# Stack of cross-attention, causal self-attention and feed-forward layers over 16 batches

A Trainium2 kernel in raw Bass, and a series of changes to it. Each change is traced through the code, then its result is given.

The kernel runs six layers (`L0`, `L1`, `SELF`, `CROSS`, `FFN`, `L3`) over 16 batches whose activations stay in `xs`. Python generates the stages (`st_T`, `st_Q`, `st_K` and so on) as timed events, sorts them so that neighbouring batches overlap, and appends instructions to five per-engine queues. Each instruction carries semaphore tokens to wait on, and `Ring` hands out buffer slots together with the tokens of their last readers. Queries and keys are split into high and low `f32r` parts and stacked in `Qp` and `Kp`, with rows 96 and up carrying the mask bias and the negated row maximum, so that one matmul yields shifted scores for `Exp`. Pool adds row biases, finishes layer norms and quantises the `L3` weights, and `PO.alone` makes each such instruction wait for the previous one issued that way.

## The inputs

The reference program's inputs, by name, type and shape:

~~~text
x: float32 [16, 256, 256]
ctx_1024: float32 [16, 120, 256]
mask_BxS2_if1: int32 [16, 120]
L0_xattn_Wq: float32 [256, 256]
L0_xattn_bq: float32 [256]
L0_xattn_Wk: float32 [256, 256]
L0_xattn_bk: float32 [256]
L0_xattn_Wv: float32 [256, 256]
L0_xattn_bv: float32 [256]
L0_xattn_Wo: float32 [256, 256]
L0_xattn_bo: float32 [256]
L0_xattn_ln_g: float32 [256]
L0_xattn_ln_b: float32 [256]
L1_xattn_Wq: float32 [256, 256]
L1_xattn_bq: float32 [256]
L1_xattn_Wk: float32 [256, 256]
L1_xattn_bk: float32 [256]
L1_xattn_Wv: float32 [256, 256]
L1_xattn_bv: float32 [256]
L1_xattn_Wo: float32 [256, 256]
L1_xattn_bo: float32 [256]
L1_xattn_gamma: float32 [256]
L1_xattn_beta: float32 [256]
L2_xattn_mq_w: float32 [16, 256, 16]
L2_xattn_mq_b: float32 [16, 16]
L2_xattn_mk_w: float32 [16, 256, 16]
L2_xattn_mk_b: float32 [16, 16]
L2_xattn_mv_w: float32 [16, 256, 16]
L2_xattn_mv_b: float32 [16, 16]
L2_xattn_m_proj_w: float32 [256, 256]
L2_xattn_m_proj_b: float32 [256]
L2_xattn_cq_w: float32 [16, 256, 16]
L2_xattn_cq_b: float32 [16, 16]
L2_xattn_ck_w: float32 [16, 256, 16]
L2_xattn_ck_b: float32 [16, 16]
L2_xattn_cv_w: float32 [16, 256, 16]
L2_xattn_cv_b: float32 [16, 16]
L2_xattn_c_proj_w: float32 [256, 256]
L2_xattn_c_proj_b: float32 [256]
L2_xattn_f_w1: float32 [256, 1024]
L2_xattn_f_b1: float32 [1024]
L2_xattn_f_w2: float32 [1024, 256]
L2_xattn_f_b2: float32 [256]
L2_xattn_ln1_g: float32 [256]
L2_xattn_ln1_b: float32 [256]
L2_xattn_ln2_g: float32 [256]
L2_xattn_ln2_b: float32 [256]
L2_xattn_ln3_g: float32 [256]
L2_xattn_ln3_b: float32 [256]
L3_xattn_Wq: float32 [256, 256]
L3_xattn_bq: float32 [256]
L3_xattn_Wk: float32 [256, 256]
L3_xattn_bk: float32 [256]
L3_xattn_Wv: float32 [256, 256]
L3_xattn_bv: float32 [256]
L3_xattn_Wo: float32 [256, 256]
L3_xattn_bo: float32 [256]
L3_xattn_ln_gamma: float32 [256]
L3_xattn_ln_beta: float32 [256]
~~~

## The kernel

This version passes the check below.

~~~python
import concourse.bass as bass
from concourse import mybir
from contextlib import ExitStack
B, S, D, C, NH, HD = 16, 256, 256, 120, 16, 16
GONE = -float(2.0 ** 100)
LAYERS = ["L0", "L1", "SELF", "CROSS", "FFN", "L3"]
EPS = {"L0": 1e-12, "L1": 1e-5}
class Engine:
    def __init__(self, sems):
        self.queue, self.sems, self.seen, self.before = [], sems, {}, None
    def __call__(self, fn, after=(), sig=None, by=1):
        waits = []
        for tok in after:
            if tok is not None and self.seen.get(tok[0], 0) < tok[1]:
                self.seen[tok[0]] = tok[1]
                waits.append(tok)
        tok = self.sems.bump(sig, by) if sig else None
        self.queue.append((waits, fn, sig, by))
        return tok
    def alone(self, fn, after=(), sig=None):
        self.before = self(fn, list(after) + [self.before], sig)
        return self.before
    def emit(self, e):
        for waits, fn, sig, by in self.queue:
            for name, value in waits:
                e.wait_ge(self.sems.handle[name], value)
            ins = fn(e)
            if sig:
                ins.then_inc(self.sems.handle[sig], by)
class Sems:
    def __init__(self):
        self.count, self.handle = {}, {}
    def bump(self, name, by):
        self.count[name] = self.count.get(name, 0) + by
        return (name, self.count[name])
class Ring:
    def __init__(self, n):
        self.n, self.i, self.back = n, 0, [[] for _ in range(n)]
    def take(self):
        s = self.i % self.n
        self.i += 1
        back, self.back[s] = self.back[s], None
        assert back is not None, "slot taken before its readers are known"
        return s, back
    def give(self, s, toks):
        self.back[s] = list(toks)
def program(nc, x_nat, x_t, ctx_t, mask, w_att, w_ff1, w_ff2, cols, rows, ident_d, causal_d, headsel_d, onehot_d, out):
    f32, f32r, bf16, i32 = mybir.dt.float32, mybir.dt.float32r, mybir.dt.bfloat16, mybir.dt.int32
    ALU, ACT, AX = mybir.AluOpType, mybir.ActivationFunctionType, mybir.AxisListType
    sems = Sems()
    PE, SC, VE, PO, SP = (Engine(sems) for _ in range(5))
    with ExitStack() as st:
        def sb(name, shape, dt=f32):
            return st.enter_context(nc.sbuf_tensor("s_" + name, shape, dt))
        xs = sb("xs", [128, B, 2, D])
        W = [sb(f"W{i}", [128, 2048]) for i in range(4)]
        Qp = [sb(f"Qp{i}", [128, 8, S], f32r) for i in range(2)]
        Kp = [sb(f"Kp{i}", [128, 16 * 256], f32r) for i in range(2)]
        PU = [sb(f"PU{i}", [128, 4, 256]) for i in range(6)]
        Vp = [sb(f"Vp{i}", [128, 2, NH * 32]) for i in range(2)]
        cT = [sb(f"cT{i}", [128, 2, 2 * C]) for i in range(2)]
        xT = [sb(f"xT{i}", [128, 2, S]) for i in range(2)]
        nt = [sb(f"nt{i}", [128, 2, D]) for i in range(2)]
        Qh = [sb(f"Qh{i}", [128, 2, S], f32r) for i in range(2)]
        Ql = [sb(f"Ql{i}", [128, 2, S], f32r) for i in range(2)]
        K0 = sb("K0", [128, 2 * 256])
        Kh = sb("Kh", [128, 2 * 2 * 256], f32r)
        Kl = sb("Kl", [128, 2 * 2 * 256], f32r)
        Os = [sb(f"Os{i}", [128, 2, S]) for i in range(2)]
        On = sb("On", [128, 2, D])
        oT = sb("oT", [128, 2, S])
        mi = sb("mi", [128, 2 * C], i32)
        mf = sb("mf", [128, 2 * C])
        mr = sb("mr", [1, 2 * C], f32r)
        nm = [sb(f"nm{i}", [128, 2, NH], f32r) for i in range(2)]
        mT = [sb(f"mT{i}", [16, S], f32r) for i in range(2)]
        Rc = sb("Rc", [128, 16])
        stt = sb("stt", [128, 2, 6])
        mv = sb("mv", [128, B, 2, 2])
        rs = sb("rs", [128, B, 2])
        half = sb("half", [128, 2])
        colv = sb("colv", [128, 26])
        rowv = [sb(f"rowv{i}", [128, 5, D]) for i in range(2)]
        ident = sb("ident", [128, 128])
        idb = sb("idb", [128, 128], bf16)
        caus = sb("caus", [128, 2, 128])
        cbf = sb("cbf", [128, 2, 128], bf16)
        hsel = sb("hsel", [128, 2])
        oneh = sb("oneh", [128, 16])
        ones = sb("ones", [128, 128])
        gq = sb("gq", [128, 16])
        ps = st.enter_context(nc.psum_tensor("ps", [128, 8, 512], f32))
        SA, SB, MI = Ring(2), Ring(2), Ring(2)
        rQp, rKp, rPU, rVp, rcT, rxT, rnt, rQ = Ring(2), Ring(2), Ring(6), Ring(2), Ring(2), Ring(2), Ring(2), Ring(2)
        rOs, rnm, rmT = Ring(2), Ring(2), Ring(2)
        free = {}
        def move(e, dst, src):
            return e.dma_start(dst.bitcast(f32), src.bitcast(f32))
        def bankA(i): return ps[:, i, :]
        def bankB(i): return ps[:, 2 + 2 * i:4 + 2 * i, :].rearrange("p b n -> p (b n)")
        def bankM(i): return ps[:, 6 + i, :]
        WSLOT = {"L0": 0, "L1": 1, "SELF": 2, "CROSS": 3, "F1": 0, "F2": 1, "L3": 2}
        ATT = ["L0", "L1", "SELF", "CROSS", "L3"]
        w_ready, r_ready, x_ready, stat_ready = {}, {}, {}, {}
        last_o, read_w, read_row = {}, {}, {}
        kstate = [None, None]
        Kv_of, Kp_of = {}, {}
        def wv(layer, m):
            return W[WSLOT[layer]][:, 512 * m:512 * m + 512].rearrange("p (k n) -> p k n", k=2)
        def col(layer, name, j):
            a = ATT.index(layer) if layer in ATT else None
            at = {"bq": lambda: 4 * a, "bk": lambda: 4 * a + 2}[name]()
            return colv[:, at + j:at + j + 1]
        c2 = sb("c2", [128, 24])
        def f_b1(j): return c2[:, j:j + 1]
        def ln_g(layer, j):
            at = 8 + 4 * ["SELF", "CROSS", "FFN", "L3"].index(layer)
            return c2[:, at + j:at + j + 1]
        def ln_b(layer, j):
            at = 10 + 4 * ["SELF", "CROSS", "FFN", "L3"].index(layer)
            return c2[:, at + j:at + j + 1]
        def load_w(slotname, src, after):
            w_ready[slotname] = SP(lambda e, s=WSLOT[slotname]: e.dma_start(W[s][:, :], src), after=after,
                                   sig=f"d_w{slotname}", by=16)
        def load_row(layer, after):
            i = LAYERS.index(layer)
            r_ready[layer] = SP(lambda e: e.dma_start(rowv[i % 2][:, :, :], rows[i:i + 1].to_broadcast([128, 5, D])
                                                      if False else rows[i].partition_broadcast(128)),
                                after=after, sig=f"d_row{i % 2}", by=16)
        def rowof(layer, k):
            return rowv[LAYERS.index(layer) % 2][:, k, :]
        cst = []
        for tile, src in ((ident, ident_d), (caus, causal_d), (hsel, headsel_d), (oneh, onehot_d)):
            cst.append(SP(lambda e, tile=tile, src=src: e.dma_start(tile[:], src), sig="d_cst", by=16))
        c_cst = SP(lambda e: e.dma_start(colv[:, 0:20], cols[:, 0:20]), sig="d_cst", by=16)
        c_cst = SP(lambda e: e.dma_start(c2[:, :], cols[:, 20:44]), sig="d_cst", by=16)
        load_w("L0", w_att[0], [])
        load_row("L0", [])
        for b in range(0, B, 4):
            t = SP(lambda e, b=b: e.dma_start(xs[:, b:b + 4, :, :], x_nat[:, b:b + 4, :, :]), sig=f"d_x{b // 4}", by=16)
            for k in range(4):
                x_ready[b + k] = t
            if b == 0:
                load_w("L1", w_att[1], [])
        load_row("L1", [])
        load_w("SELF", w_att[2], [])
        load_w("CROSS", w_att[3], [])
        c_idb = VE(lambda e: e.tensor_copy(idb[:, :], ident[:, :]), after=[c_cst], sig="v_cst")
        c_cbf = VE(lambda e: e.tensor_copy(cbf[:, :, :], caus[:, :, :]), after=[c_cst], sig="v_cst")
        c_half = PO.alone(lambda e: e.memset(half[:, :], -0.5), sig="p_cst")
        c_ones = PO.alone(lambda e: e.memset(ones[:, :], 1.0), sig="p_cst")
        for i in range(2):
            t = PO.alone(lambda e, i=i: e.memset(Vp[i][:, :, :], 0.0), sig="p_vp")
            t = PO.alone(lambda e, i=i: e.memset(Vp[i][:, :, :].rearrange("p j (h c) -> p (j h) c", c=32)[:, :, 16:17], 1.0),
                   after=[t], sig="p_vp")
            rVp.give(i, [t])
            t = VE(lambda e, i=i: e.memset(Qp[i][96:128, :, :].bitcast(f32), 1.0), sig="v_qp1")
            rQp.give(i, [t])
        def kv_keys(layer): return 256 if layer == "SELF" else 2 * C
        def st_T(layer, b, it):
            if layer == "L0":
                s, back = rxT.take()
                it["xT"] = s
                it["t_xT"] = SP(lambda e: e.dma_start(xT[s][:, :, :], x_t[:, b, :, :]), after=back, sig=f"d_xT{s}", by=16)
                it["src_free"] = None
                rel = [x_ready[b]]
                x_ready[b] = PO.alone(lambda e: e.tensor_tensor(xs[:, b, :, :], xs[:, b, :, :],
                                rowof(layer, 0).rearrange("p (o n) -> p o n", o=1).to_broadcast([128, 2, D]), ALU.add),
                                after=rel + [r_ready[layer]], sig="p_bo")
                read_row[layer] = x_ready[b]
                return
            if layer != "L1":
                n, back = rnt.take()
                for q in range(2):
                    t = VE(lambda e, q=q: e.tensor_scalar(nt[n][:, q, :], xs[:, b, q, :], mv[:, b, q, 0:1], rs[:, b, q:q + 1],
                                                          ALU.subtract, ALU.mult),
                           after=back + [stat_ready[b], x_ready[b]], sig="v_n")
                src, t_src, who = nt[n][:, :, :], t, n
                t_norm = t
            else:
                src, t_src, who, t_norm = xs[:, b, :, :], x_ready[b], None, None
            m, back = MI.take()
            for f in range(2):
                for q in range(2):
                    t_pe = PE(lambda e, f=f, q=q: e.transpose(bankM(m)[:, f * 256 + q * 128:f * 256 + q * 128 + 128],
                                                              src[:, q, 128 * f:128 * f + 128], ident[:, :]),
                              after=back + [t_src, c_cst], sig="pe_T" if f * q else None)
            s, back = rxT.take()
            if who is not None:
                rnt.give(who, [t_pe])
                for f in range(2):
                    t = VE(lambda e, f=f: e.tensor_scalar(xT[s][:, f, :], bankM(m)[:, f * 256:f * 256 + 256],
                                                          ln_g(layer, f), ln_b(layer, f), ALU.mult, ALU.add),
                           after=back + [t_pe], sig="v_xT")
            else:
                t = SC(lambda e: e.activation(xT[s][:, :, :].rearrange("p a n -> p (a n)"), bankM(m), ACT.Copy),
                       after=back + [t_pe], sig="a_xT")
            MI.give(m, [t])
            it["xT"], it["t_xT"] = s, t
            x_ready[b] = PO.alone(lambda e: e.tensor_tensor(xs[:, b, :, :], xs[:, b, :, :],
                            rowof(layer, 0).rearrange("p (o n) -> p o n", o=1).to_broadcast([128, 2, D]), ALU.add),
                            after=[t_norm or t_pe, x_ready[b], r_ready[layer]], sig="p_bo")
            read_row[layer] = x_ready[b]
        def st_Q(layer, b, it):
            s, m_ = it["xT"], MI.take()
            m, back = m_
            for g in range(2):
                for k in range(2):
                    t = PE(lambda e, g=g, k=k: e.matmul(bankM(m)[:, g * 256:g * 256 + 256],
                                                        wv(layer, 0)[:, k, 128 * g:128 * g + 128], xT[s][:, k, :],
                                                        start=(k == 0), stop=(k == 1)),
                           after=back + [it["t_xT"], w_ready[layer]], sig="pe_Q" if g * k else None)
            it["xT_free"] = [t]
            if layer != "SELF":
                rxT.give(s, [t])
            r, back = rQ.take()
            for g in range(2):
                th = SC(lambda e, g=g: e.activation(Qh[r][:, g, :], bankM(m)[:, g * 256:g * 256 + 256], ACT.Identity,
                                                    bias=col(layer, "bq", g)), after=back + [t, c_cst], sig="a_Qh")
            for g in range(2):
                tl = VE(lambda e, g=g: e.scalar_tensor_tensor(Ql[r][:, g, :], bankM(m)[:, g * 256:g * 256 + 256],
                                                              col(layer, "bq", g), Qh[r][:, g, :].bitcast(f32),
                                                              ALU.add, ALU.subtract), after=back + [th], sig="v_Ql")
            MI.give(m, [tl])
            qs, back = rQp.take()
            v = Qp[qs][:, :, :].rearrange("p (g a) n -> p g a n", a=4)
            for part, (src, ts) in enumerate(((Qh, th), (Qh, th), (Ql, tl))):
                for a in range(4):
                    td = SP(lambda e, src=src, part=part, a=a: move(e, v[32 * part:32 * part + 32, :, a, :],
                                                                     src[r][32 * a:32 * a + 32, :, :]),
                            after=back + [ts], sig=f"d_Qp{qs}", by=16)
            rQ.give(r, [td])
            it["Qp"], it["t_Qp"] = qs, td
        def k_const(layer, ks, back):
            n = kv_keys(layer)
            key = (n, layer == "L0")
            if kstate[ks] == key:
                return []
            kstate[ks] = key
            return [PO.alone(lambda e: e.tensor_copy(Kp[ks][96:128, 0:16 * n].rearrange("p (h n) -> p h n", n=n),
                                               oneh[96:128, :].rearrange("p (h o) -> p h o", o=1).to_broadcast([32, 16, n])),
                       after=back + [c_cst], sig="p_kc")]
        def st_K(layer, b, it):
            if layer != "SELF" and b % 2:
                it["Kp"], it["t_Kp"] = Kp_of[layer, b - 1]
                return
            n = kv_keys(layer)
            if layer == "SELF":
                s, src, t_src = it["xT"], xT[it["xT"]], it["t_xT"]
            else:
                s, back = rcT.take()
                src = cT[s]
                t_src = SP(lambda e: e.dma_start(cT[s][:, :, :], ctx_t[:, b // 2, :, :]), after=back, sig=f"d_cT{s}", by=16)
                it["cT"], it["t_cT"] = s, t_src
            if layer == "L0":
                tm = SP(lambda e: e.dma_start(mi[:, :], mask[b // 2].partition_broadcast(128)),
                        after=free.get("mi", []), sig="d_mi", by=16)
                t1 = VE(lambda e: e.tensor_scalar(mf[:, :], mi[:, :], 0.0, None, ALU.not_equal),
                        after=[tm] + free.get("mf", []), sig="v_mf")
                t2 = VE(lambda e: e.tensor_scalar(mr[:, :], mi[0:1, :], 0.0, GONE, ALU.is_equal, ALU.mult),
                        after=[tm] + free.get("mr", []), sig="v_mf")
                free["mi"] = [t2]
            m, back = MI.take()
            for g in range(2):
                for k in range(2):
                    t = PE(lambda e, g=g, k=k: e.matmul(bankM(m)[:, g * 256:g * 256 + n],
                                                        wv(layer, 1)[:, k, 128 * g:128 * g + 128], src[:, k, 0:n],
                                                        start=(k == 0), stop=(k == 1)),
                           after=back + [t_src, w_ready[layer]], sig="pe_K" if g * k else None)
            it["k_pe"] = t
            for g in range(2):
                if layer == "L0":
                    t0 = VE(lambda e, g=g: e.scalar_tensor_tensor(K0[:, g * n:g * n + n], bankM(m)[:, g * 256:g * 256 + n],
                                                                  col(layer, "bk", g), mf[:, 0:n], ALU.add, ALU.mult),
                            after=free.get("K0", []) + [t, t1], sig="v_K0")
                else:
                    t0 = VE(lambda e, g=g: e.tensor_scalar(K0[:, g * n:g * n + n], bankM(m)[:, g * 256:g * 256 + n],
                                                           col(layer, "bk", g), None, ALU.add),
                            after=free.get("K0", []) + [t], sig="v_K0")
            MI.give(m, [t0])
            if layer == "L0":
                free["mf"] = [t0]
            v0 = K0[:, 0:2 * n].rearrange("p (g n) -> p g n", g=2)
            vh = Kh[:, 0:4 * n].rearrange("p (g c n) -> p g c n", g=2, c=2)
            vl = Kl[:, 0:4 * n].rearrange("p (g c n) -> p g c n", g=2, c=2)
            for c in range(2):
                th = SC(lambda e, c=c: e.activation(vh[:, :, c, :], v0, ACT.Copy, scale=hsel[:, c:c + 1]),
                        after=free.get("Kh", []) + [t0, c_cst], sig="a_Kh")
            for c in range(2):
                tl = VE(lambda e, c=c: e.scalar_tensor_tensor(vl[:, :, c, :], v0, hsel[:, c:c + 1],
                                                              vh[:, :, c, :].bitcast(f32), ALU.mult, ALU.subtract),
                        after=free.get("Kh", []) + [th], sig="v_Kl")
            free["K0"] = [tl]
            ks, back = rKp.take()
            tc = k_const(layer, ks, back)
            dst = Kp[ks][:, 0:16 * n].rearrange("p (g a r) -> p g a r", g=2, a=4)
            sh = Kh[:, 0:4 * n].rearrange("p (g r) -> p g r", g=2)
            sl = Kl[:, 0:4 * n].rearrange("p (g r) -> p g r", g=2)
            for part, (sv, ts) in enumerate(((sh, th), (sl, tl), (sh, th))):
                for a in range(4):
                    td = SP(lambda e, sv=sv, part=part, a=a: move(e, dst[32 * part:32 * part + 32, :, a, :],
                                                                   sv[32 * a:32 * a + 32, :, :]),
                            after=back + [ts], sig=f"d_Kp{ks}", by=16)
            if layer == "L0":
                td = SP(lambda e: move(e, Kp[ks][96:97, 0:16 * n].rearrange("p (h n) -> p h n", n=n),
                                              mr[0:1, :].rearrange("p (o n) -> p o n", o=1).to_broadcast([1, 16, n])),
                        after=back + tc + [t2], sig=f"d_Kp{ks}", by=16)
                free["mr"] = [td]
            free["Kh"] = [td]
            it["Kp"], it["t_Kp"] = ks, [td] + tc
            Kp_of[layer, b] = (ks, it["t_Kp"])
            Kv_of[layer, b, "src"] = (s, src, t_src)
        def st_V(layer, b, it):
            if layer != "SELF" and b % 2:
                it["Vp"], it["t_Vp"] = Kv_of[layer, b - 1, "V"]
                return
            s, src, t_src = Kv_of[layer, b, "src"]
            p = 128 if layer == "SELF" else C
            m, back = MI.take()
            for j in range(2):
                for k in range(2):
                    t = PE(lambda e, j=j, k=k: e.matmul(bankM(m)[0:p, j * 256:j * 256 + 256], src[:, k, p * j:p * j + p],
                                                        wv(layer, 2)[:, k, :], start=(k == 0), stop=(k == 1)),
                           after=back + [t_src, w_ready[layer]], sig="pe_V" if j * k else None)
            if layer == "SELF":
                rxT.give(s, it["xT_free"] + [it["k_pe"], t])
            else:
                rcT.give(s, [it["k_pe"], t])
            vs, back = rVp.take()
            for j in range(2):
                tv = VE(lambda e, j=j: e.tensor_tensor(Vp[vs][0:p, j, :].rearrange("p (h c) -> p h c", c=32)[:, :, 0:16],
                                                       bankM(m)[0:p, j * 256:j * 256 + 256].rearrange("p (h c) -> p h c", c=16),
                                                       rowof(layer, 3)[0:p].rearrange("p (h c) -> p h c", c=16), ALU.add),
                        after=back + [t, r_ready[layer]], sig="v_V")
            MI.give(m, [tv])
            it["Vp"], it["t_Vp"] = vs, tv
            Kv_of[layer, b, "V"] = (vs, tv)
        def kview(layer, ks):
            n = kv_keys(layer)
            return Kp[ks][:, 0:16 * n].rearrange("p (h n) -> p h n", n=n)
        def st_A(layer, b, it, k):
            qs, ks = it["Qp"], it["Kp"]
            kv = kview(layer, ks)
            need = [it["t_Qp"]] + it["t_Kp"]
            if k == 0:
                it["nm"], it["nm_back"] = rnm.take()
            a, back = SA.take()
            nmt = nm[it["nm"]]
            if layer != "SELF":
                q, quad = k // 4, k % 4
                for u in range(2):
                    t = 2 * quad + u
                    tp = PE(lambda e, t=t, u=u: e.matmul(bankA(a)[:, 240 * u:240 * u + 240].rearrange("p (h n) -> p h n", h=2),
                                                         Qp[qs][0:97, t, 128 * q:128 * q + 128],
                                                         kv[0:97, 2 * t:2 * t + 2, C * (b % 2):C * (b % 2) + C],
                                                         start=True, stop=True),
                            after=back + need, sig="pe_A" if u else None)
                o, i_ = nmt[:, q, 4 * quad:4 * quad + 4], bankA(a)[:, 0:480].rearrange("p (h n) -> p h n", h=4)
            elif k < 4:
                PE(lambda e: e.matmul(bankA(a), idb[:, :], cbf[:, 0:1, :].to_broadcast([128, 4, 128]), start=True, stop=False),
                   after=back + [c_idb, c_cbf])
                for u in range(2):
                    t = 2 * k + u
                    tp = PE(lambda e, t=t, u=u: e.matmul(bankA(a)[:, 256 * u:256 * u + 256].rearrange("p (h n) -> p h n", h=2),
                                                         Qp[qs][0:97, t, 0:128], kv[0:97, 2 * t:2 * t + 2, 0:128],
                                                         start=False, stop=(u == 1)),
                            after=need, sig="pe_A" if u else None)
                o, i_ = nmt[:, 0, 4 * k:4 * k + 4], bankA(a).rearrange("p (h n) -> p h n", h=4)
            else:
                t = k - 4
                PE(lambda e: e.matmul(bankA(a), Qp[qs][0:97, t, 128:256],
                                      Kp[ks][0:97, 512 * t:512 * t + 512], start=True, stop=False),
                   after=back + need)
                tp = PE(lambda e: e.matmul(bankA(a).rearrange("p (h n) -> p h n", h=2)[:, :, 128:256], idb[:, :],
                                           cbf[:, 0:1, :].to_broadcast([128, 2, 128]), start=False, stop=True), sig="pe_A")
                o, i_ = nmt[:, 1, 2 * t:2 * t + 2], bankA(a).rearrange("p (h n) -> p h n", h=2)
            tv = VE(lambda e: e.tensor_reduce(o, i_, AX.X, ALU.max, negate=True), after=it["nm_back"] + [tp], sig="v_max")
            SA.give(a, [tv])
            it["t_nm"] = tv
        def st_M(layer, b, it):
            m, back = MI.take()
            for q in range(2):
                t = PE(lambda e, q=q: e.transpose(bankM(m)[0:16, 128 * q:128 * q + 128], nm[it["nm"]][:, q, :].bitcast(f32),
                                                  ident[:, :]), after=back + [it["t_nm"]], sig="pe_M" if q else None)
            rnm.give(it["nm"], [t])
            s, back = rmT.take()
            ta = SC(lambda e: e.activation(mT[s][:, :], bankM(m)[0:16, 0:256], ACT.Copy), after=back + [t], sig="a_mT")
            MI.give(m, [ta])
            td = SP(lambda e: move(e, Qp[it["Qp"]][97:113, :, :],
                                          mT[s][:, :].rearrange("p (o n) -> p o n", o=1).to_broadcast([16, 8, S])),
                    after=[ta], sig=f"d_mT{it['Qp']}", by=16)
            rmT.give(s, [td])
            it["t_mT"] = td
        def st_B(layer, b, it, k):
            qs, ks = it["Qp"], it["Kp"]
            kv = kview(layer, ks)
            s, back = SB.take()
            u, uback = rPU.take()
            need = back + [it["t_mT"]]
            kp = 128 if layer == "SELF" else C
            if layer != "SELF":
                for j in range(4):
                    h = 4 * k + j
                    tp = PE(lambda e, h=h, j=j: e.matmul(bankB(s)[0:C, 256 * j:256 * j + 256],
                                                         kv[0:113, h, C * (b % 2):C * (b % 2) + C],
                                                         Qp[qs][0:113, h // 2, :], start=True, stop=True),
                            after=need, sig="pe_B" if j == 3 else None)
            elif k % 3 < 2:
                for bank in range(2):
                    v = bankB(s)[:, 512 * bank:512 * bank + 512]
                    for j in range(2):
                        h = 8 * (k // 3) + 4 * (k % 3) + 2 * bank + j
                        PE(lambda e, h=h, j=j, v=v: e.matmul(v[:, 256 * j:256 * j + 256], kv[0:113, h, 0:128],
                                                             Qp[qs][0:113, h // 2, :], start=(j == 0), stop=False), after=need)
                    tp = PE(lambda e, v=v: e.matmul(v.rearrange("p (h n) -> p h n", h=2)[:, :, 0:128], idb[:, :],
                                                    cbf[:, 1:2, :].to_broadcast([128, 2, 128]), start=False, stop=True),
                            sig="pe_B" if bank else None)
            else:
                for bank in range(2):
                    v = bankB(s)[:, 512 * bank:512 * bank + 512]
                    PE(lambda e, v=v: e.matmul(v, idb[:, :], cbf[:, 1:2, :].to_broadcast([128, 4, 128]),
                                               start=True, stop=False), after=need)
                    for j in range(4):
                        h = 8 * (k // 3) + 4 * bank + j
                        tp = PE(lambda e, h=h, j=j, v=v: e.matmul(v[:, 128 * j:128 * j + 128], kv[0:113, h, 128:256],
                                                                  Qp[qs][0:113, h // 2, 128:256], start=False, stop=(j == 3)),
                                sig="pe_B" if bank * (j == 3) else None)
            ta = SC(lambda e: e.activation(PU[u][0:kp, :, :].rearrange("p a n -> p (a n)"), bankB(s)[0:kp, :], ACT.Exp, scale=0.25),
                    after=uback + [tp], sig="a_exp")
            SB.give(s, [ta])
            it.setdefault("P", []).append((u, ta))
            nb = 6 if layer == "SELF" else 4
            if k == nb - 1:
                rQp.give(qs, [tp])
                if layer == "SELF":
                    rKp.give(ks, [tp])
                elif b % 2:
                    rKp.give(ks, [tp])
        def st_PV(layer, b, it, hf):
            self_ = layer == "SELF"
            m, back = MI.take()
            vs, tv = it["Vp"], it["t_Vp"]
            per = 3 if self_ else 2
            units = it["P"][per * hf:per * hf + per]
            need = back + [tv] + [x[1] for x in units]
            if self_:
                for gr in range(2):
                    for j in range(4):
                        h = 8 * hf + 4 * gr + j
                        PE(lambda e, gr=gr, j=j, h=h: e.matmul(bankM(m)[32 * j:32 * j + 32, 256 * gr:256 * gr + 256],
                                                               Vp[vs][:, 0, 32 * h:32 * h + 32], PU[units[gr][0]][:, j, :],
                                                               start=True, stop=False, tile_position=(0, 32 * j)), after=need)
                    for j in range(4):
                        h = 8 * hf + 4 * gr + j
                        w = PU[units[2][0]][:, :, :].rearrange("p a (c n) -> p (a c) n", n=128)
                        t = PE(lambda e, gr=gr, j=j, h=h, w=w: e.matmul(bankM(m)[32 * j:32 * j + 32, 256 * gr + 128:256 * gr + 256],
                                                                        Vp[vs][:, 1, 32 * h:32 * h + 32], w[:, 4 * gr + j, :],
                                                                        start=False, stop=True, tile_position=(0, 32 * j)),
                               sig="pe_PV" if gr * (j == 3) else None)
            else:
                for gr in range(2):
                    for j in range(4):
                        h = 8 * hf + 4 * gr + j
                        t = PE(lambda e, gr=gr, j=j, h=h: e.matmul(bankM(m)[32 * j:32 * j + 32, 256 * gr:256 * gr + 256],
                                                                   Vp[vs][0:C, b % 2, 32 * h:32 * h + 32],
                                                                   PU[units[gr][0]][0:C, j, :],
                                                                   start=True, stop=True, tile_position=(0, 32 * j)),
                               after=need, sig="pe_PV" if gr * (j == 3) else None)
            for u, _ in units:
                rPU.give(u, [t])
            if hf and (self_ or b % 2):
                rVp.give(vs, [t])
            o, back = rOs.take()
            ta = SC(lambda e: e.activation(Os[o][:, :, :].rearrange("p a n -> p (a n)"), bankM(m), ACT.Copy),
                    after=back + [t], sig="a_O")
            MI.give(m, [ta])
            it["Os", hf] = (o, ta)
        def st_ON(layer, b, it, hf):
            o, ta = it["Os", hf]
            m, back = MI.take()
            for q in range(2):
                for gr in range(2):
                    t = PE(lambda e, q=q, gr=gr: e.transpose(bankM(m)[:, 256 * q + 128 * gr:256 * q + 128 * gr + 128],
                                                             Os[o][:, gr, 128 * q:128 * q + 128], ident[:, :]),
                           after=back + [ta], sig="pe_ON" if q * gr else None)
            rOs.give(o, [t])
            v = bankM(m).rearrange("p (q h c) -> p q h c", q=2, c=32)
            tr = VE(lambda e: e.reciprocal(Rc[:, :].rearrange("p (q h o) -> p q h o", q=2, o=1), v[:, :, :, 16:17]),
                    after=free.get("Rc", []) + [t], sig="v_R")
            tn = VE(lambda e: e.tensor_tensor(On[:, :, 128 * hf:128 * hf + 128].rearrange("p q (h c) -> p q h c", c=16),
                                              v[:, :, :, 0:16],
                                              Rc[:, :].rearrange("p (q h o) -> p q h o", q=2, o=1).to_broadcast([128, 2, 8, 16]),
                                              ALU.mult), after=free.get("On", []) + [tr], sig="v_On")
            MI.give(m, [tn])
            free["Rc"] = [tn]
            it["t_On"] = tn
        def st_OT(layer, b, it):
            m, back = MI.take()
            for f in range(2):
                for q in range(2):
                    t = PE(lambda e, f=f, q=q: e.transpose(bankM(m)[:, 256 * f + 128 * q:256 * f + 128 * q + 128],
                                                           On[:, q, 128 * f:128 * f + 128], ident[:, :]),
                           after=back + [it["t_On"]], sig="pe_OT" if f * q else None)
            free["On"] = [t]
            ta = SC(lambda e: e.activation(oT[:, :, :].rearrange("p a n -> p (a n)"), bankM(m), ACT.Copy),
                    after=free.get("oT", []) + [t], sig="a_oT")
            MI.give(m, [ta])
            it["t_oT"] = ta
        def stats(b, after, eps):
            for q in range(2):
                t = VE(lambda e, q=q: e.bn_stats(stt[:, q, :], xs[:, b, q, :]), after=after + free.get("stt", []), sig="v_st")
            for q in range(2):
                t2 = VE(lambda e, q=q: e.bn_aggr(mv[:, b, q, :], stt[:, q, :]), after=[t], sig="v_ag")
            free["stt"] = [t2]
            t3 = PO.alone(lambda e: e.tensor_scalar(rs[:, b, :], mv[:, b, :, 1], eps, None, ALU.add), after=[t2], sig="p_rs")
            t4 = PO.alone(lambda e: e.tensor_tensor(rs[:, b, :], rs[:, b, :], half[:, :], ALU.pow), after=[t3, c_half], sig="p_rs")
            stat_ready[b] = t4
        def after_layer(layer, b, m, t_pe):
            t = VE(lambda e: e.tensor_tensor(xs[:, b, :, :].rearrange("p a n -> p (a n)"), bankM(m),
                                             xs[:, b, :, :].rearrange("p a n -> p (a n)"), ALU.add),
                   after=[t_pe, x_ready[b]], sig="v_y")
            MI.give(m, [t])
            x_ready[b] = t
            if layer == "L3":
                SP(lambda e: e.dma_start(out[:, b, :, :], xs[:, b, :, :]), after=[t], sig="d_out", by=16)
                return
            if layer in ("L0", "L1"):
                stats(b, [t], EPS[layer])
                for q in range(2):
                    t = VE(lambda e, q=q: e.tensor_scalar(xs[:, b, q, :], xs[:, b, q, :], mv[:, b, q, 0:1], rs[:, b, q:q + 1],
                                                          ALU.subtract, ALU.mult), after=[stat_ready[b]], sig="v_ln")
                t = PO.alone(lambda e: e.tensor_tensor(xs[:, b, :, :], xs[:, b, :, :],
                       rowof(layer, 1).rearrange("p (o n) -> p o n", o=1).to_broadcast([128, 2, D]), ALU.mult), after=[t], sig="p_ln")
                t = PO.alone(lambda e: e.tensor_tensor(xs[:, b, :, :], xs[:, b, :, :],
                       rowof(layer, 2).rearrange("p (o n) -> p o n", o=1).to_broadcast([128, 2, D]), ALU.add), after=[t], sig="p_ln")
                x_ready[b] = t
                read_row[layer] = t
            if layer != "L0":
                stats(b, [x_ready[b]], 1e-5)
        def st_O(layer, b, it):
            m, back = MI.take()
            for q in range(2):
                for k in range(2):
                    t = PE(lambda e, q=q, k=k: e.matmul(bankM(m)[:, 256 * q:256 * q + 256], oT[:, k, 128 * q:128 * q + 128],
                                                        wv(layer, 3)[:, k, :], start=(k == 0), stop=(k == 1)),
                           after=back + [it["t_oT"]], sig="pe_O" if q * k else None)
            free["oT"] = [t]
            read_w[layer] = t
            after_layer(layer, b, m, t)
        def st_F1(layer, b, it, k):
            s, back = SB.take()
            w1 = W[WSLOT["F1"]][:, :].rearrange("p (k n) -> p k n", k=2)
            for j in range(4):
                mt = 4 * k + j
                for kk in range(2):
                    t = PE(lambda e, j=j, kk=kk, mt=mt: e.matmul(bankB(s)[:, 256 * j:256 * j + 256],
                                                                 w1[:, kk, 128 * mt:128 * mt + 128], xT[it["xT"]][:, kk, :],
                                                                 start=(kk == 0), stop=(kk == 1)),
                           after=back + [it["t_xT"], w_ready["F1"]], sig="pe_F1" if kk * (j == 3) else None)
            if k:
                rxT.give(it["xT"], [t])
            u, uback = rPU.take()
            for j in range(2):
                ta = SC(lambda e, j=j: e.activation(PU[u][:, j, :], bankB(s)[:, 256 * j:256 * j + 256], ACT.Relu,
                                                    bias=f_b1(4 * k + j)), after=uback + [t, c_cst], sig="a_F")
            for j in range(2, 4):
                tv = VE(lambda e, j=j: e.tensor_scalar(PU[u][:, j, :], bankB(s)[:, 256 * j:256 * j + 256], f_b1(4 * k + j), 0.0,
                                                       ALU.add, ALU.max), after=uback + [t, c_cst], sig="v_F")
            SB.give(s, [ta, tv])
            it.setdefault("H", []).append((u, ta, tv))
        def st_F2(layer, b, it, q):
            if q == 0:
                it["m"], back = MI.take()
            else:
                back = []
            m = it["m"]
            w2 = W[WSLOT["F2"]][:, :].rearrange("p (k n) -> p k n", k=8)
            for k in range(8):
                u, ta, tv = it["H"][k // 4]
                t = PE(lambda e, k=k, u=u: e.matmul(bankM(m)[:, 256 * q:256 * q + 256], PU[u][:, k % 4, 128 * q:128 * q + 128],
                                                    w2[:, k, :], start=(k == 0), stop=(k == 7)),
                       after=back + [ta, tv, w_ready["F2"]], sig="pe_F2" if k == 7 else None)
            if q:
                for u, _, _ in it["H"]:
                    rPU.give(u, [t])
                after_layer(layer, b, m, t)
        def quantise():
            s = W[WSLOT["L3"]]
            tq = []
            for m in range(4):
                w = s[:, 512 * m:512 * m + 512]
                u, back = rPU.take()
                a1 = PU[u][:, 0:2, :].rearrange("p a n -> p (a n)")
                b1 = PU[u][:, 2:4, :].rearrange("p a n -> p (a n)")
                t = VE(lambda e, w=w, m=m: e.tensor_reduce(gq[:, 4 * m:4 * m + 1], w, AX.X, ALU.add, apply_absolute_value=True),
                       after=[w_ready["L3"]], sig="v_q")
                mb, mback = MI.take()
                tp = PE(lambda e, m=m, mb=mb: e.matmul(bankM(mb)[:, 0:1], ones[:, :], gq[:, 4 * m:4 * m + 1], start=True, stop=True),
                        after=mback + [t, c_ones], sig="pe_q")
                t = VE(lambda e, m=m, mb=mb: e.tensor_scalar(gq[:, 4 * m + 1:4 * m + 2], bankM(mb)[:, 0:1], 1.0 / 65536, None, ALU.mult),
                       after=[tp], sig="v_q")
                MI.give(mb, [t])
                t = VE(lambda e, m=m: e.tensor_scalar(gq[:, 4 * m + 2:4 * m + 3], gq[:, 4 * m + 1:4 * m + 2], 1e-5, 0.5, ALU.add, ALU.mult),
                       after=[t], sig="v_q")
                t = VE(lambda e, m=m: e.tensor_scalar(gq[:, 4 * m + 3:4 * m + 4], gq[:, 4 * m + 2:4 * m + 3], -1.0, None, ALU.mult),
                       after=[t], sig="v_q")
                VE(lambda e, w=w, m=m, a1=a1: e.tensor_scalar(a1, w, gq[:, 4 * m + 2:4 * m + 3], gq[:, 4 * m + 1:4 * m + 2],
                                                              ALU.is_gt, ALU.mult), after=back + [t])
                t = VE(lambda e, w=w, m=m, b1=b1: e.tensor_scalar(b1, w, gq[:, 4 * m + 3:4 * m + 4], gq[:, 4 * m + 1:4 * m + 2],
                                                                  ALU.is_lt, ALU.mult), after=back + [t], sig="v_q")
                t = PO.alone(lambda e, a1=a1, b1=b1: e.tensor_tensor(a1, a1, b1, ALU.subtract), after=[t], sig="p_q")
                t = PO.alone(lambda e, a1=a1, b1=b1, w=w: e.tensor_tensor(b1, a1, w, ALU.subtract), after=[t], sig="p_q")
                t = PO.alone(lambda e, b1=b1, w=w: e.tensor_tensor(w, w, b1, ALU.add), after=[t], sig="p_q")
                rPU.give(u, [t])
                tq.append(t)
            w_ready["L3"] = tq[-1]
        events = []
        def at(time, fn):
            events.append((time, len(events), fn))
        for li, layer in enumerate(LAYERS):
            for b in range(B):
                i = 16 * li + b
                it = {}
                at(i + .05, lambda layer=layer, b=b, it=it: st_T(layer, b, it))
                if layer == "FFN":
                    for k in range(2):
                        at(i + .5 + .2 * k, lambda layer=layer, b=b, it=it, k=k: st_F1(layer, b, it, k))
                        at(i + 1.1 + .2 * k, lambda layer=layer, b=b, it=it, k=k: st_F2(layer, b, it, k))
                    continue
                at(i + .40, lambda layer=layer, b=b, it=it: st_Q(layer, b, it))
                at(i + .48, lambda layer=layer, b=b, it=it: st_K(layer, b, it))
                at(i + .65, lambda layer=layer, b=b, it=it: st_V(layer, b, it))
                na = 12 if layer == "SELF" else 8
                nb = 6 if layer == "SELF" else 4
                for k in range(na):
                    at(i + 1.0 + .44 * k / na, lambda layer=layer, b=b, it=it, k=k: st_A(layer, b, it, k))
                at(i + 1.5, lambda layer=layer, b=b, it=it: st_M(layer, b, it))
                for k in range(nb):
                    at(i + 1.78 + .6 * k / nb, lambda layer=layer, b=b, it=it, k=k: st_B(layer, b, it, k))
                at(i + 2.24, lambda layer=layer, b=b, it=it: st_PV(layer, b, it, 0))
                at(i + 2.42, lambda layer=layer, b=b, it=it: st_ON(layer, b, it, 0))
                at(i + 2.55, lambda layer=layer, b=b, it=it: st_PV(layer, b, it, 1))
                at(i + 2.70, lambda layer=layer, b=b, it=it: st_ON(layer, b, it, 1))
                at(i + 2.85, lambda layer=layer, b=b, it=it: st_OT(layer, b, it))
                at(i + 2.98, lambda layer=layer, b=b, it=it: st_O(layer, b, it))
        at(20.5, lambda: load_w("F1", w_ff1, [read_w["L0"]]))
        at(20.6, lambda: load_row("SELF", [read_row["L0"]]))
        at(36.5, lambda: load_w("F2", w_ff2, [read_w["L1"]]))
        at(36.6, lambda: load_row("CROSS", [read_row["L1"]]))
        at(52.5, lambda: load_w("L3", w_att[4], [read_w["SELF"]]))
        at(52.6, lambda: load_row("FFN", [read_row["SELF"]]))
        at(68.6, lambda: load_row("L3", [read_row["CROSS"]]))
        at(67.3, quantise)
        for _, _, fn in sorted(events, key=lambda x: x[:2]):
            fn()
        SP.queue.append(([("d_out", 16 * B)], lambda e: None, None, 0))
        for name in sems.count:
            sems.handle[name] = st.enter_context(nc.semaphore(name))
        block = st.enter_context(nc.Block())
        @block.sync
        def _(e): SP.emit(e)
        @block.gpsimd
        def _(e): PO.emit(e)
        @block.scalar
        def _(e): SC.emit(e)
        @block.vector
        def _(e): VE.emit(e)
        @block.tensor
        def _(e): PE.emit(e)
def kernel(**inputs):
    import numpy as np
    import concourse.bacc as bacc
    from concourse.bass_utils import run_bass_kernel_spmd
    g = {k: np.asarray(v) for k, v in inputs.items()}
    def lhs(w):
        return np.ascontiguousarray(w.reshape(2, 128, -1).transpose(1, 0, 2))
    def att(ws):
        return np.stack([lhs(w) for w in ws], 1).reshape(128, 2048)
    def heads(w):
        return w.transpose(1, 0, 2).reshape(D, D)
    p = "L2_xattn_"
    w_att = np.stack([
        att([g["L0_xattn_W" + c].T for c in "qkvo"]),
        att([g["L1_xattn_W" + c].T for c in "qkvo"]),
        att([heads(g[p + "m" + c + "_w"]) for c in "qkv"] + [g[p + "m_proj_w"]]),
        att([heads(g[p + "c" + c + "_w"]) for c in "qkv"] + [g[p + "c_proj_w"]]),
        att([g["L3_xattn_W" + c].T for c in "qkvo"]),
    ])
    w_ff1 = lhs(g[p + "f_w1"]).reshape(128, 2048)
    w_ff2 = np.ascontiguousarray(g[p + "f_w2"].reshape(8, 128, D).transpose(1, 0, 2)).reshape(128, 2048)
    def column(v):
        return v.reshape(-1, 128).T
    cols = np.concatenate([column(g[n]) for n in (
        "L0_xattn_bq", "L0_xattn_bk", "L1_xattn_bq", "L1_xattn_bk", p + "mq_b", p + "mk_b", p + "cq_b", p + "ck_b",
        "L3_xattn_bq", "L3_xattn_bk", p + "f_b1", p + "ln1_g", p + "ln1_b", p + "ln2_g", p + "ln2_b",
        p + "ln3_g", p + "ln3_b", "L3_xattn_ln_gamma", "L3_xattn_ln_beta")], 1)
    blank = np.zeros((D,), np.float32)
    rows = np.stack([np.stack([v.reshape(D) for v in r] + [blank] * (5 - len(r))) for r in (
        (g["L0_xattn_bo"], g["L0_xattn_ln_g"], g["L0_xattn_ln_b"], g["L0_xattn_bv"]),
        (g["L1_xattn_bo"], g["L1_xattn_gamma"], g["L1_xattn_beta"], g["L1_xattn_bv"]),
        (g[p + "m_proj_b"], blank, blank, g[p + "mv_b"]),
        (g[p + "c_proj_b"], blank, blank, g[p + "cv_b"]),
        (g[p + "f_b2"],),
        (g["L3_xattn_bo"], blank, blank, g["L3_xattn_bv"]))])
    part = np.arange(128)
    causal = np.stack([np.where(part[None, :] > part[:, None], GONE, 0.0),
                       np.where(part[:, None] > part[None, :], GONE, 0.0)], 1).astype(np.float32)
    headsel = np.stack([(part // 16) % 2 == 0, (part // 16) % 2 == 1], 1).astype(np.float32)
    onehot = (part[:, None] == 97 + np.arange(16)[None, :]).astype(np.float32)
    arrays = {
        "x_nat": g["x"].reshape(B, 2, 128, D).transpose(2, 0, 1, 3),
        "x_t": g["x"].transpose(2, 0, 1).reshape(2, 128, B, S).transpose(1, 2, 0, 3),
        "ctx_t": g["ctx_1024"].reshape(B // 2, 2 * C, 2, 128).transpose(3, 0, 2, 1),
        "mask": g["mask_BxS2_if1"].reshape(B // 2, 2 * C),
        "w_att": w_att, "w_ff1": w_ff1, "w_ff2": w_ff2, "cols": cols, "rows": rows,
        "ident": np.eye(128, dtype=np.float32), "causal": causal, "headsel": headsel, "onehot": onehot,
    }
    arrays = {k: np.ascontiguousarray(v) for k, v in arrays.items()}
    nc = bacc.Bacc("TRN2", target_bir_lowering=False, num_devices=1)
    args = [nc.dram_tensor(k, a.shape, mybir.dt.from_np(a.dtype), kind="ExternalInput").ap() for k, a in arrays.items()]
    args.append(nc.dram_tensor("out", (128, B, 2, D), mybir.dt.float32, kind="ExternalOutput").ap())
    program(nc, *args)
    r = run_bass_kernel_spmd(nc, [arrays], core_ids=[0])
    o = np.asarray(r.results[0]["out"])
    return np.ascontiguousarray(o.transpose(1, 2, 0, 3)).reshape(B, S, D)
~~~

## The check

Each version is built for the chip and then run in the instruction-level simulator with its race detector on. The run must end, and the outputs must be finite and agree with the reference within bounds. A version can fail by a data race (a PSUM bank conflict among them), a semaphore race, a deadlock, NaN or inf, wrong values, a read of memory that it has not written, or a refusal by the build. The simulator fills memory that was never written with NaN and refuses most reads of bytes that still belong to an earlier tile.

## Change 1, to the kernel above

~~~diff
--- before.py
+++ after.py
@@ -226,8 +226,8 @@
             v = Qp[qs][:, :, :].rearrange("p (g a) n -> p g a n", a=4)
             for part, (src, ts) in enumerate(((Qh, th), (Qh, th), (Ql, tl))):
                 for a in range(4):
-                    td = SP(lambda e, src=src, part=part, a=a: move(e, v[32 * part:32 * part + 32, :, a, :],
-                                                                     src[r][32 * a:32 * a + 32, :, :]),
+                    td = SP(lambda e, src=src, part=part, a=a: e.dma_start(v[32 * part:32 * part + 32, :, a, :],
+                                                                           src[r][32 * a:32 * a + 32, :, :]),
                             after=back + [ts], sig=f"d_Qp{qs}", by=16)
             rQ.give(r, [td])
             it["Qp"], it["t_Qp"] = qs, td
@@ -237,7 +237,7 @@
             if kstate[ks] == key:
                 return []
             kstate[ks] = key
-            return [PO.alone(lambda e: e.tensor_copy(Kp[ks][96:128, 0:16 * n].rearrange("p (h n) -> p h n", n=n),
+            return [PO(lambda e: e.tensor_copy(Kp[ks][96:128, 0:16 * n].rearrange("p (h n) -> p h n", n=n),
                                                oneh[96:128, :].rearrange("p (h o) -> p h o", o=1).to_broadcast([32, 16, n])),
                        after=back + [c_cst], sig="p_kc")]
         def st_K(layer, b, it):
~~~

In `st_Q` the copies into `Qp` call `e.dma_start` on the tiles as declared instead of through `move`, and `k_const` issues its `tensor_copy` with `PO` instead of `PO.alone`. Two things are to be checked: whether the SP queue may carry a copy from `Qh` or `Ql` to `Qp` with both sides typed `f32r`, and whether `back` and `c_cst` alone order the write of `Kp[ks][96:128]`.

`Qh`, `Ql` and `Qp` are declared `f32r`. `move` bitcasts both sides to `f32`, and the twelve copies of each `st_Q` now bypass it, so `e.dma_start` gets a float32r source and a float32r destination on the SP queue. The Trainium skill, in "DMA: Bandwidth & Descriptors", says that a float32r source is read as float32, so a float32r destination always casts, and that only GpSimd may issue a casting DMA. The first copy, from `Qh`, is refused while `@block.sync` is emitted.

The Pool copy writes rows 96 to 127 of `Kp[ks]`. `c_cst` is the sixth `d_cst` token, value 96, so `oneh` has landed; `back` is empty on first use and later holds the slot's last `pe_B`. Those bytes are ordered. `self.before` no longer holds the copy, though, so the next `PO.alone` does not wait for `p_kc`. But no Pool instruction outside `k_const` touches `oneh` or `Kp`, and the matmuls that read `Kp` wait for `p_kc` through `t_Kp`, so the bytes of `oneh` and `Kp` stay ordered.

Verdict: the build refuses it.

Result: the version was refused by the build.

~~~text
ValueError: only gpsimd can initiate dmas that cast (dtypes that differ, or float32r to float32r), but attempted to cast in_=AP(tensor=SBTensorHandle(name='s_Qh0', shape=VecI64([128, 2, 256]), dtype=dt.float32r, base_partition=0, manual_sbuf_range=None, manual_base_name=None, donated_from=None), offset=0, ap=[[512, 32], [256, 2], [1, 256]], const_val=None, runtime_checks=(), dep_tracking_offset=None) to out=AP(tensor=SBTensorHandle(name='s_Qp0', shape=VecI64([128, 8, 256]), dtype=dt.float32r, base_partition=0, manual_sbuf_range=None, manual_base_name=None, donated_from=None), offset=0, ap=[[2048, 32], [1024, 2], [1, 256]], const_val=None, runtime_checks=(), dep_tracking_offset=None)
  line 660, in program: @block.sync
  line 661, in _: def _(e): SP.emit(e)
  line 27, in emit: ins = fn(e)
[cut]
~~~

## Change 2, to the kernel above

~~~diff
--- before.py
+++ after.py
@@ -7,7 +7,7 @@
 EPS = {"L0": 1e-12, "L1": 1e-5}
 class Engine:
     def __init__(self, sems):
-        self.queue, self.sems, self.seen, self.before = [], sems, {}, None
+        self.queue, self.sems, self.seen = [], sems, {}
     def __call__(self, fn, after=(), sig=None, by=1):
         waits = []
         for tok in after:
@@ -17,9 +17,6 @@
         tok = self.sems.bump(sig, by) if sig else None
         self.queue.append((waits, fn, sig, by))
         return tok
-    def alone(self, fn, after=(), sig=None):
-        self.before = self(fn, list(after) + [self.before], sig)
-        return self.before
     def emit(self, e):
         for waits, fn, sig, by in self.queue:
             for name, value in waits:
@@ -147,14 +144,14 @@
         load_w("CROSS", w_att[3], [])
         c_idb = VE(lambda e: e.tensor_copy(idb[:, :], ident[:, :]), after=[c_cst], sig="v_cst")
         c_cbf = VE(lambda e: e.tensor_copy(cbf[:, :, :], caus[:, :, :]), after=[c_cst], sig="v_cst")
-        c_half = PO.alone(lambda e: e.memset(half[:, :], -0.5), sig="p_cst")
-        c_ones = PO.alone(lambda e: e.memset(ones[:, :], 1.0), sig="p_cst")
+        c_half = PO(lambda e: e.memset(half[:, :], -0.5), sig="p_cst")
+        c_ones = PO(lambda e: e.memset(ones[:, :], 1.0), sig="p_cst")
         for i in range(2):
-            t = PO.alone(lambda e, i=i: e.memset(Vp[i][:, :, :], 0.0), sig="p_vp")
-            t = PO.alone(lambda e, i=i: e.memset(Vp[i][:, :, :].rearrange("p j (h c) -> p (j h) c", c=32)[:, :, 16:17], 1.0),
+            t = PO(lambda e, i=i: e.memset(Vp[i][:, :, :], 0.0), sig="p_vp")
+            t = PO(lambda e, i=i: e.memset(Vp[i][:, :, :].rearrange("p j (h c) -> p (j h) c", c=32)[:, :, 16:17], 1.0),
                    after=[t], sig="p_vp")
             rVp.give(i, [t])
-            t = VE(lambda e, i=i: e.memset(Qp[i][96:128, :, :].bitcast(f32), 1.0), sig="v_qp1")
+            t = VE(lambda e, i=i: e.memset(Qp[i][96:128, :, :], 1.0), sig="v_qp1")
             rQp.give(i, [t])
         def kv_keys(layer): return 256 if layer == "SELF" else 2 * C
         def st_T(layer, b, it):
@@ -164,7 +161,7 @@
                 it["t_xT"] = SP(lambda e: e.dma_start(xT[s][:, :, :], x_t[:, b, :, :]), after=back, sig=f"d_xT{s}", by=16)
                 it["src_free"] = None
                 rel = [x_ready[b]]
-                x_ready[b] = PO.alone(lambda e: e.tensor_tensor(xs[:, b, :, :], xs[:, b, :, :],
+                x_ready[b] = PO(lambda e: e.tensor_tensor(xs[:, b, :, :], xs[:, b, :, :],
                                 rowof(layer, 0).rearrange("p (o n) -> p o n", o=1).to_broadcast([128, 2, D]), ALU.add),
                                 after=rel + [r_ready[layer]], sig="p_bo")
                 read_row[layer] = x_ready[b]
@@ -197,7 +194,7 @@
                        after=back + [t_pe], sig="a_xT")
             MI.give(m, [t])
             it["xT"], it["t_xT"] = s, t
-            x_ready[b] = PO.alone(lambda e: e.tensor_tensor(xs[:, b, :, :], xs[:, b, :, :],
+            x_ready[b] = PO(lambda e: e.tensor_tensor(xs[:, b, :, :], xs[:, b, :, :],
                             rowof(layer, 0).rearrange("p (o n) -> p o n", o=1).to_broadcast([128, 2, D]), ALU.add),
                             after=[t_norm or t_pe, x_ready[b], r_ready[layer]], sig="p_bo")
             read_row[layer] = x_ready[b]
@@ -237,7 +234,7 @@
             if kstate[ks] == key:
                 return []
             kstate[ks] = key
-            return [PO.alone(lambda e: e.tensor_copy(Kp[ks][96:128, 0:16 * n].rearrange("p (h n) -> p h n", n=n),
+            return [PO(lambda e: e.tensor_copy(Kp[ks][96:128, 0:16 * n].rearrange("p (h n) -> p h n", n=n),
                                                oneh[96:128, :].rearrange("p (h o) -> p h o", o=1).to_broadcast([32, 16, n])),
                        after=back + [c_cst], sig="p_kc")]
         def st_K(layer, b, it):
@@ -512,8 +509,8 @@
             for q in range(2):
                 t2 = VE(lambda e, q=q: e.bn_aggr(mv[:, b, q, :], stt[:, q, :]), after=[t], sig="v_ag")
             free["stt"] = [t2]
-            t3 = PO.alone(lambda e: e.tensor_scalar(rs[:, b, :], mv[:, b, :, 1], eps, None, ALU.add), after=[t2], sig="p_rs")
-            t4 = PO.alone(lambda e: e.tensor_tensor(rs[:, b, :], rs[:, b, :], half[:, :], ALU.pow), after=[t3, c_half], sig="p_rs")
+            t3 = PO(lambda e: e.tensor_scalar(rs[:, b, :], mv[:, b, :, 1], eps, None, ALU.add), after=[t2], sig="p_rs")
+            t4 = PO(lambda e: e.tensor_tensor(rs[:, b, :], rs[:, b, :], half[:, :], ALU.pow), after=[t3, c_half], sig="p_rs")
             stat_ready[b] = t4
         def after_layer(layer, b, m, t_pe):
             t = VE(lambda e: e.tensor_tensor(xs[:, b, :, :].rearrange("p a n -> p (a n)"), bankM(m),
@@ -529,9 +526,9 @@
                 for q in range(2):
                     t = VE(lambda e, q=q: e.tensor_scalar(xs[:, b, q, :], xs[:, b, q, :], mv[:, b, q, 0:1], rs[:, b, q:q + 1],
                                                           ALU.subtract, ALU.mult), after=[stat_ready[b]], sig="v_ln")
-                t = PO.alone(lambda e: e.tensor_tensor(xs[:, b, :, :], xs[:, b, :, :],
+                t = PO(lambda e: e.tensor_tensor(xs[:, b, :, :], xs[:, b, :, :],
                        rowof(layer, 1).rearrange("p (o n) -> p o n", o=1).to_broadcast([128, 2, D]), ALU.mult), after=[t], sig="p_ln")
-                t = PO.alone(lambda e: e.tensor_tensor(xs[:, b, :, :], xs[:, b, :, :],
+                t = PO(lambda e: e.tensor_tensor(xs[:, b, :, :], xs[:, b, :, :],
                        rowof(layer, 2).rearrange("p (o n) -> p o n", o=1).to_broadcast([128, 2, D]), ALU.add), after=[t], sig="p_ln")
                 x_ready[b] = t
                 read_row[layer] = t
@@ -608,9 +605,9 @@
                                                               ALU.is_gt, ALU.mult), after=back + [t])
                 t = VE(lambda e, w=w, m=m, b1=b1: e.tensor_scalar(b1, w, gq[:, 4 * m + 3:4 * m + 4], gq[:, 4 * m + 1:4 * m + 2],
                                                                   ALU.is_lt, ALU.mult), after=back + [t], sig="v_q")
-                t = PO.alone(lambda e, a1=a1, b1=b1: e.tensor_tensor(a1, a1, b1, ALU.subtract), after=[t], sig="p_q")
-                t = PO.alone(lambda e, a1=a1, b1=b1, w=w: e.tensor_tensor(b1, a1, w, ALU.subtract), after=[t], sig="p_q")
-                t = PO.alone(lambda e, b1=b1, w=w: e.tensor_tensor(w, w, b1, ALU.add), after=[t], sig="p_q")
+                t = PO(lambda e, a1=a1, b1=b1: e.tensor_tensor(a1, a1, b1, ALU.subtract), after=[t], sig="p_q")
+                t = PO(lambda e, a1=a1, b1=b1, w=w: e.tensor_tensor(b1, a1, w, ALU.subtract), after=[t], sig="p_q")
+                t = PO(lambda e, b1=b1, w=w: e.tensor_tensor(w, w, b1, ALU.add), after=[t], sig="p_q")
                 rPU.give(u, [t])
                 tq.append(t)
             w_ready["L3"] = tq[-1]
~~~

The change removes `Engine.alone`, issues every Pool instruction through `PO` with only its own `after` list, and drops `.bitcast(f32)` from the `memset` of `Qp`. Two things are to be checked: whether each Pool instruction touching bytes of an earlier Pool instruction waits for it through that list, and whether a `memset` may write `Qp[i][96:128, :, :]` as `f32r`.

The second memset of `Vp[i]` has `after=[t]`. In `stats`, `t4` waits for `t3` and `c_half`. The `p_ln` add waits for its multiply, the `p_q` instructions wait in a chain, and each `p_bo` add waits for `x_ready[b]`, the last writer of `xs[:, b, :, :]`. Shared bytes are therefore ordered.

`k_const` is the only Pool instruction on 32 partitions, and it waits for `back + [c_cst]`. The `p_bo` add of the next batch waits only for `x_ready[1]` and `r_ready["L0"]`, both DMAs. The two share no bytes: the copy touches only `oneh` and `Kp`, the add only `xs` and `rowv`.

`Qp` is declared `f32r`, and `memset(Qp[i][96:128, :, :], 1.0)` names its output in that type. MEMSET only fills a constant's bits and cannot write float32r. The mantissa of 1.0 is zero, so the type and not the value is at fault. The instruction stands third on the Vector queue, behind `c_idb` and `c_cbf`, and the build refuses it while emitting `@block.vector`.

Verdict: the build refuses it.

Result: the version was refused by the build.

~~~text
AssertionError: memset: ap has dtype dt.float32r, which MEMSET cannot write (the compiler back end fails NEFF generation with NCC_IXCG864, an ISA check); memset a float32 bitcast of the access pattern instead, ap.bitcast(dt.float32), which fills it with the constant's float32 bits (a float32r matmul truncates the low 12 mantissa bits of whatever the tile holds)
  line 663, in program: @block.vector
  line 664, in _: def _(e): VE.emit(e)
  line 24, in emit: ins = fn(e)
  line 154, in <lambda>: t = VE(lambda e, i=i: e.memset(Qp[i][96:128, :, :], 1.0), sig="v_qp1")
~~~

## Change 3, to the kernel above

~~~diff
--- before.py
+++ after.py
@@ -529,9 +529,9 @@
                 for q in range(2):
                     t = VE(lambda e, q=q: e.tensor_scalar(xs[:, b, q, :], xs[:, b, q, :], mv[:, b, q, 0:1], rs[:, b, q:q + 1],
                                                           ALU.subtract, ALU.mult), after=[stat_ready[b]], sig="v_ln")
-                t = PO.alone(lambda e: e.tensor_tensor(xs[:, b, :, :], xs[:, b, :, :],
+                t = PO(lambda e: e.tensor_tensor(xs[:, b, :, :], xs[:, b, :, :],
                        rowof(layer, 1).rearrange("p (o n) -> p o n", o=1).to_broadcast([128, 2, D]), ALU.mult), after=[t], sig="p_ln")
-                t = PO.alone(lambda e: e.tensor_tensor(xs[:, b, :, :], xs[:, b, :, :],
+                t = PO(lambda e: e.tensor_tensor(xs[:, b, :, :], xs[:, b, :, :],
                        rowof(layer, 2).rearrange("p (o n) -> p o n", o=1).to_broadcast([128, 2, D]), ALU.add), after=[t], sig="p_ln")
                 x_ready[b] = t
                 read_row[layer] = t
@@ -608,9 +608,9 @@
                                                               ALU.is_gt, ALU.mult), after=back + [t])
                 t = VE(lambda e, w=w, m=m, b1=b1: e.tensor_scalar(b1, w, gq[:, 4 * m + 3:4 * m + 4], gq[:, 4 * m + 1:4 * m + 2],
                                                                   ALU.is_lt, ALU.mult), after=back + [t], sig="v_q")
-                t = PO.alone(lambda e, a1=a1, b1=b1: e.tensor_tensor(a1, a1, b1, ALU.subtract), after=[t], sig="p_q")
-                t = PO.alone(lambda e, a1=a1, b1=b1, w=w: e.tensor_tensor(b1, a1, w, ALU.subtract), after=[t], sig="p_q")
-                t = PO.alone(lambda e, b1=b1, w=w: e.tensor_tensor(w, w, b1, ALU.add), after=[t], sig="p_q")
+                t = PO(lambda e, a1=a1, b1=b1: e.tensor_tensor(a1, a1, b1, ALU.subtract), after=[t], sig="p_q")
+                t = PO(lambda e, a1=a1, b1=b1, w=w: e.tensor_tensor(b1, a1, w, ALU.subtract), after=[t], sig="p_q")
+                t = PO(lambda e, b1=b1, w=w: e.tensor_tensor(w, w, b1, ALU.add), after=[t], sig="p_q")
                 rPU.give(u, [t])
                 tq.append(t)
             w_ready["L3"] = tq[-1]
~~~

The two `p_ln` instructions in `after_layer` and the three `p_q` instructions in `quantise` are issued with `PO` instead of `PO.alone`. Two things are to be checked: whether each wait on `p_ln` guarantees that the multiply or add on `xs` it stands for has finished, and whether the `after` lists in `quantise` order every Pool access of `a1`, `b1` and `w`.

Each `after_layer` of `L0` and `L1` bumps `p_ln` twice, 64 times in all. On visit n the add waits for value 2n-1 and `x_ready[b]` becomes 2n. All these instructions cover partitions 0 to 127. The Trainium skill, in "GPSIMD Engine Reference", says that a core starts the next instruction after finishing its share of the last, and that completion needs all eight cores. Increments thus arrive in queue order, and each value stands for its own instruction.

The 32-partition copy of `k_const` stays on `PO.alone`. Before a later `p_ln` comes the `p_rs` pair, which waits for that copy through `self.before`. Before a later copy comes a `p_bo` add, at 16.05 against 16.48 for `L1`, whose completion covers the earlier `p_ln`.

In `quantise` the first `p_q` waits for the Vector write of `b1`, the second for the first, and the third for the second. The four rounds take four different slots of six in `rPU` and four different column ranges `w`, and every `k_const` copy is queued before 67.3. All Pool accesses are ordered.

Verdict: it passes the check.

Result: the version passed the check.

## Change 4, to the kernel above

~~~diff
--- before.py
+++ after.py
@@ -147,14 +147,14 @@
         load_w("CROSS", w_att[3], [])
         c_idb = VE(lambda e: e.tensor_copy(idb[:, :], ident[:, :]), after=[c_cst], sig="v_cst")
         c_cbf = VE(lambda e: e.tensor_copy(cbf[:, :, :], caus[:, :, :]), after=[c_cst], sig="v_cst")
-        c_half = PO.alone(lambda e: e.memset(half[:, :], -0.5), sig="p_cst")
-        c_ones = PO.alone(lambda e: e.memset(ones[:, :], 1.0), sig="p_cst")
+        c_half = PO(lambda e: e.memset(half[:, :], -0.5), sig="p_cst")
+        c_ones = PO(lambda e: e.memset(ones[:, :], 1.0), sig="p_cst")
         for i in range(2):
-            t = PO.alone(lambda e, i=i: e.memset(Vp[i][:, :, :], 0.0), sig="p_vp")
-            t = PO.alone(lambda e, i=i: e.memset(Vp[i][:, :, :].rearrange("p j (h c) -> p (j h) c", c=32)[:, :, 16:17], 1.0),
+            t = PO(lambda e, i=i: e.memset(Vp[i][:, :, :], 0.0), sig="p_vp")
+            t = PO(lambda e, i=i: e.memset(Vp[i][:, :, :].rearrange("p j (h c) -> p (j h) c", c=32)[:, :, 16:17], 1.0),
                    after=[t], sig="p_vp")
             rVp.give(i, [t])
-            t = VE(lambda e, i=i: e.memset(Qp[i][96:128, :, :].bitcast(f32), 1.0), sig="v_qp1")
+            t = VE(lambda e, i=i: e.memset(Qp[i][96:128, :, :], 1.0), sig="v_qp1")
             rQp.give(i, [t])
         def kv_keys(layer): return 256 if layer == "SELF" else 2 * C
         def st_T(layer, b, it):
~~~

The six setup memsets of `half`, `ones` and `Vp` are issued with `PO` instead of `PO.alone`, and the `memset` of `Qp` loses its `.bitcast(f32)`. Two things are to be checked: whether each wait on `p_cst` or `p_vp` guarantees that the memset it stands for has finished, and whether a `memset` may write `Qp[i][96:128, :, :]` as `f32r`.

The memsets of `half` and `ones` bump `p_cst` to 1 and 2; those of `Vp` bump `p_vp` to 1 through 4. All cover 128 partitions. By the Trainium skill's "GPSIMD Engine Reference", each Q7 core takes the next instruction after its share of the last, and completion needs all eight cores, so the increments come in queue order. `c_half` at 1 therefore stands for `half`, and `c_ones` at 2 for both. The 1.0 memset of each `Vp[i]` still has `after=[t]`, value 1 or 3, and `rVp` hands out 2 and 4. These waits hold.

`Qp` is declared as `[128, 8, S], f32r`. The Vector memset fills 32 partitions of 2048 elements each with the constant 1.0, and its output now has type float32r. MEMSET takes no input that it could convert; it fills a constant's bits and cannot write float32r. The mantissa of 1.0 is zero, so the type alone is at fault. The memset is third on the Vector queue, after `c_idb` and `c_cbf`, and the build refuses it while emitting `@block.vector`.

Verdict: the build refuses it.

Result: the version was refused by the build.

~~~text
AssertionError: memset: ap has dtype dt.float32r, which MEMSET cannot write (the compiler back end fails NEFF generation with NCC_IXCG864, an ISA check); memset a float32 bitcast of the access pattern instead, ap.bitcast(dt.float32), which fills it with the constant's float32 bits (a float32r matmul truncates the low 12 mantissa bits of whatever the tile holds)
  line 666, in program: @block.vector
  line 667, in _: def _(e): VE.emit(e)
  line 27, in emit: ins = fn(e)
  line 157, in <lambda>: t = VE(lambda e, i=i: e.memset(Qp[i][96:128, :, :], 1.0), sig="v_qp1")
~~~
